# A change to a kernel

A Trainium2 kernel in Tile. Each change is traced through the code before it is run; then its result is given, and at the end why.

## The inputs

From the reference program:

~~~python
kernel_name = 'mk_macaron_d4_jaxref_r8_278f67'
~~~

The reference program's inputs, by name, type and shape:

~~~text
L0_attn_x: float32 [1, 2048, 128]
L0_attn_Wq: float32 [128, 1024]
L0_attn_Wk: float32 [128, 256]
L0_attn_Wv: float32 [128, 256]
L0_attn_Wconv: float32 [1536, 4]
L0_attn_Wa: float32 [128, 16]
L0_attn_Walpha: float32 [128, 16]
L0_attn_Wb: float32 [128, 4]
L0_attn_A_log: float32 [16]
L0_attn_dt_bias: float32 [16]
L0_attn_norm_w: float32 [64]
L0_attn_Wo: float32 [1024, 128]
L0_ffn_router_w: float32 [8, 128]
L0_ffn_router_b: float32 [8]
L0_ffn_expert_w: float32 [8, 128, 128]
L0_ffn_expert_b: float32 [8, 128]
L1_attn_W_in: float32 [128, 384]
L1_attn_b_in: float32 [384]
L1_attn_W_out: float32 [128, 128]
L1_attn_b_out: float32 [128]
L1_ffn_rw1: float32 [128, 128]
L1_ffn_rb1: float32 [128]
L1_ffn_rw2: float32 [128, 8]
L1_ffn_rb2: float32 [8]
L1_ffn_we1: float32 [8, 128, 512]
L1_ffn_be1: float32 [8, 512]
L1_ffn_we2: float32 [8, 512, 128]
L1_ffn_be2: float32 [8, 128]
L2_attn_guidance_trajectories: float32 [64, 128]
L2_ffn_router_gate: float32 [8, 128]
L2_ffn_w_gate: float32 [8, 512, 128]
L2_ffn_router_up: float32 [8, 128]
L2_ffn_w_up: float32 [8, 512, 128]
L2_ffn_router_down: float32 [8, 512]
L2_ffn_w_down: float32 [8, 128, 512]
L3_attn_a: float32 [128]
L3_attn_b: float32 [128]
L3_attn_w_out: float32 [128, 128]
L3_attn_b_out: float32 [128]
L3_ffn_router_w: float32 [128, 16]
L3_ffn_wg_r: float32 [16, 128, 32]
L3_ffn_wu_r: float32 [16, 128, 32]
L3_ffn_wd_r: float32 [16, 32, 128]
L3_ffn_wg_s: float32 [2, 128, 64]
L3_ffn_wu_s: float32 [2, 128, 64]
L3_ffn_wd_s: float32 [2, 64, 128]
~~~

## The kernel

This version passes the check below. Parts that the changes do not touch are left out, as marked.

~~~python
from contextlib import ExitStack
import numpy as np
import concourse.bass as bass
import concourse.tile as tile
# ... lines 5 to 23 stand in the diff
        self.tc, self.nc, self.ins = tc, tc.nc, ins
        nc = self.nc
        self.cpool = ctx.enter_context(tc.tile_pool(name="const", bufs=1))
        self.xnpool = ctx.enter_context(tc.tile_pool(name="xnpool", bufs=2))
        self.x = self.keep("x", [P, T])
        for b in range(NB):
            nc.sync.dma_start(self.x[:, blk(b)], ins["xT"][:, blk(b)])
        c = self.load("c128", [P, C_END])
        d = self.load("c16", [16, D_END])
        self.vec = self.load("vec", [P, V_END])
        self.row = self.keep("row", [P, R_END])
        nc.sync.dma_start(self.row, ins["row"].partition_broadcast(P))
        self.ident = c[:, C_ID : C_ID + P]
        self.upto = c[:, C_M : C_M + P]
# ... lines 38 to 44 stand in the diff
        self.sel16 = d[:, D_S16 : D_S16 + 512].rearrange("p (c m) -> p c m", c=4)
        self.ones = self.keep("ones", [P, P])
        nc.vector.memset(self.ones, 1.0)
        self.avg = self.keep("avg", [P, P])
        nc.vector.memset(self.avg, 1.0 / P)
        self.eps = self.keep("eps", [P, 2])
        nc.vector.memset(self.eps[:, 0:1], 1e-5)
        nc.vector.memset(self.eps[:, 1:2], 1e-6)
    def keep(self, name, shape):
        return self.cpool.tile(shape, F32, tag=name, name=name)
    def load(self, name, shape, pool=None, tag=None):
        t = (pool or self.cpool).tile(shape, F32, tag=tag or name, name=name)
        self.nc.sync.dma_start(t, self.ins[name])
        return t
    def col(self, at):
        return self.vec[:, at : at + 1]
    def layernorm(self):
        nc, tc = self.nc, self.tc
        xn = self.xnpool.tile([P, T], F32, tag="xn", name="xn")
        with tc.tile_pool(name="ln_s", bufs=2) as sp, tc.tile_pool(
            name="ln_p", bufs=3, space=PSUM
        ) as pp:
            var = pp.tile([P, BLK], F32, tag="var", name="ln_var", bufs=1)
            for b in range(NB):
                mean = pp.tile([P, BLK], F32, tag="bc", name="ln_mean")
                nc.tensor.matmul(mean, lhsT=self.avg, rhs=self.x[:, blk(b)], start=True, stop=True)
                nc.vector.tensor_tensor(xn[:, blk(b)], self.x[:, blk(b)], mean, ALU.subtract)
                sq = sp.tile([P, BLK], F32, tag="sq", name="ln_sq")
                nc.scalar.activation(sq, xn[:, blk(b)], AF.Square)
# ... lines 74 to 76 left out
            std = sp.tile([P, BLK], F32, tag="std", name="ln_std", bufs=1)
            nc.scalar.activation(std, var, AF.Sqrt, bias=self.eps[:, 0:1])
            rstd = sp.tile([P, BLK], F32, tag="rstd", name="ln_rstd", bufs=1)
            nc.vector.reciprocal(rstd, std)
            for b in range(NB):
                rb = pp.tile([P, BLK], F32, tag="bc", name="ln_rb")
                at = slice(32 * b, 32 * b + 1)
                nc.tensor.matmul(rb, lhsT=self.ones[at], rhs=rstd[at], start=True, stop=True)
                nc.vector.tensor_tensor(xn[:, blk(b)], xn[:, blk(b)], rb, ALU.mult)
        return xn
    def first_of_max(self, sp, l, E, k):
        nc = self.nc
        mx = sp.tile([P, 4], F32, tag=f"mx{k}", name="rt_mx")
        nc.vector.tensor_reduce(mx, l, AX.X, ALU.max)
        eq = sp.tile([P, 4, E], F32, tag="eq", name="rt_eq")
        nc.vector.tensor_tensor(eq, l, over(mx, E), ALU.is_equal)
        nc.vector.tensor_tensor(
            eq, eq, self.rev[E].unsqueeze(1).to_broadcast([P, 4, E]), ALU.mult
        )
        m2 = sp.tile([P, 4], F32, tag="m2", name="rt_m2")
        nc.vector.tensor_reduce(m2, eq, AX.X, ALU.max)
        oh = sp.tile([P, 4, E], F32, tag=f"oh{k}", name="rt_oh")
        nc.vector.tensor_tensor(oh, eq, over(m2, E), ALU.is_equal)
        return mx, oh
    def router(self, sp, pp, lg, E, mode, bias=None):
        nc = self.nc
        l = sp.tile([P, 4, E], F32, tag="l", name="rt_l")
        if bias is None:
            nc.vector.tensor_copy(l, lg)
        else:
            nc.vector.tensor_tensor(l, lg, bias.unsqueeze(1).to_broadcast([P, 4, E]), ALU.add)
        mx, mask = self.first_of_max(sp, l, E, 1)
        if mode != "top1":
            l2 = sp.tile([P, 4, E], F32, tag="l2", name="rt_l2")
            nc.vector.scalar_tensor_tensor(l2, mask, -BIG, l, ALU.mult, ALU.add)
            _, oh2 = self.first_of_max(sp, l2, E, 2)
            nc.vector.tensor_tensor(mask, mask, oh2, ALU.add)
        ex = sp.tile([P, 4, E], F32, tag="ex", name="rt_ex")
        nc.vector.tensor_tensor(ex, l, over(mx, E), ALU.subtract)
        nc.scalar.activation(ex, ex, AF.Exp)
# ... lines 117 to 119 left out
        if mode == "top2":
            nc.vector.tensor_tensor(ex, ex, mask, ALU.mult)
        nc.vector.tensor_reduce(s, ex, AX.X, ALU.add)
        nc.vector.reciprocal(r, s)
        nc.vector.tensor_tensor(cmb, ex, over(r, E), ALU.mult)
        if mode != "top2":
            nc.vector.tensor_tensor(cmb, cmb, mask, ALU.mult)
        if mode == "top2p":
            nc.vector.tensor_reduce(s, cmb, AX.X, ALU.add)
            nc.vector.tensor_scalar(s, s, 1e-9, None, ALU.add)
            nc.vector.reciprocal(r, s)
            nc.vector.tensor_tensor(cmb, cmb, over(r, E), ALU.mult)
        ct_ps = pp.tile([P, BLK], F32, tag="sm", name="rt_ct_ps")
        for i in range(4):
            nc.tensor.transpose(ct_ps[0:E, i * P : (i + 1) * P], cmb[:, i, :], self.ident)
        ct = sp.tile([E, BLK], F32, tag="ct", name="rt_ct")
        nc.scalar.copy(ct, ct_ps[0:E, :])
        return ct
    def logits(self, pp, src, w, E):
# ... lines 139 to 142 left out
        for i in range(4):
            for k in range(nk):
                self.nc.tensor.matmul(
                    lg[:, i, :], lhsT=src(i, k), rhs=w[k], start=k == 0, stop=k == nk - 1
# ... lines 147 to 152 left out
    def add_to_x(self, b, y, factor):
        xb = self.x[:, blk(b)]
        self.nc.vector.scalar_tensor_tensor(xb, y, factor, xb, ALU.mult, ALU.add)
def blk(b):
    return slice(b * BLK, (b + 1) * BLK)
def tok(b, i):
    return slice(b * BLK + i * P, b * BLK + (i + 1) * P)
def over(a, n):
    return a.unsqueeze(2).to_broadcast([a.shape[0], a.shape[1], n])
def moe_top1(net, w):
    nc, tc = net.nc, net.tc
    xn = net.layernorm()
    with tc.tile_pool(name="f0_s", bufs=2) as sp, tc.tile_pool(name="f0_p", bufs=2, space=PSUM) as pp:
        def route(b):
            lg = net.logits(pp, lambda i, k: xn[:, tok(b, i)], [w["rw0"]], 8)
            return net.router(sp, pp, lg, 8, "top1", net.row[:, R_RB0 : R_RB0 + 8])
        def experts(b, ct):
            y = pp.tile([P, BLK], F32, tag="y", name="f0_y")
            for e in range(8):
                cb = net.spread(pp, net.sel8[:, e, :], ct)
                xs = sp.tile([P, BLK], F32, tag="xs", name="f0_xs", bufs=3)
                nc.vector.tensor_tensor(xs, xn[:, blk(b)], cb, ALU.mult)
# ... lines 175 to 177 left out
        ahead = route(0)
        for b in range(NB):
            ct, ahead = ahead, route(b + 1) if b + 1 < NB else None
            experts(b, ct)
def gated_attention(net, w):
    nc, tc = net.nc, net.tc
    xn = net.layernorm()
    with ExitStack() as ctx:
        kp = ctx.enter_context(tc.tile_pool(name="ga_k", bufs=1))
        sp = ctx.enter_context(tc.tile_pool(name="ga_s", bufs=2))
        pp = ctx.enter_context(tc.tile_pool(name="ga_p", bufs=2, space=PSUM))
        wal = kp.tile([P, 8, 2, 64], F32, tag="wal", name="ga_wal")
# ... lines 190 to 192 left out
        decay = kp.tile([P, 16], F32, tag="decay", name="ga_decay")
        nc.scalar.activation(decay, net.row[:, R_AL : R_AL + 16], AF.Exp)
        nc.vector.tensor_scalar(decay, decay, -1.0, None, ALU.mult)
        halo = kp.tile([P, 12, 3], F32, tag="halo", name="ga_halo")
        nc.vector.memset(halo, 0.0)
        state = kp.tile([P, 2, 4, P], F32, tag="state", name="ga_state")
        diag = kp.tile([P, 2, 4, 2, P], F32, tag="diag", name="ga_diag")
        nc.vector.memset(diag.rearrange("p a b c d -> p (a b c d)"), 0.0)
        def gates(b):
# ... lines 202 to 204 left out
            for i in range(4):
                nc.tensor.matmul(
                    z_ps[:, i, :], lhsT=xn[:, tok(b, i)], rhs=w["wab"], start=True, stop=True
                )
            z = sp.tile([P, 4, 16], F32, tag="z", name="ga_zs")
            dt = net.row[:, R_DT : R_DT + 16].unsqueeze(1).to_broadcast([P, 4, 16])
            nc.vector.tensor_tensor(z, z_ps[:, :, 0:16], dt, ALU.add)
# ... lines 212 to 234 left out
        def conv(b, c, lhsT, out):
            ps = pp.tile([P, BLK], F32, tag="pj", name="ga_proj")
# ... lines 237 to 249 left out
        def projections(b, beta):
# ... lines 251 to 270 left out
            for p in range(2):
# ... lines 272 to 275 left out
                for i in range(4):
                    at = slice(i * P, (i + 1) * P)
# ... lines 278 to 282 left out
            for p in range(2):
# ... lines 284 to 286 left out
                for i in range(4):
                    at = slice(i * P, (i + 1) * P)
# ... lines 289 to 296 left out
        def chunk(b, i, p, q, kt, kv, g):
            first, last = (b, i) == (0, 0), (b, i) == (NB - 1, 3)
            at = slice(i * P, (i + 1) * P)
# ... lines 300 to 331 left out
            for step in range(3):
                s_ps = pp.tile([P, 2, BLK], F32, tag="ds", name="ga_s")
                for h in range(2):
                    half = slice(64 * h, 64 * h + 64)
                    nc.tensor.matmul(
                        s_ps[:, h, :].rearrange("p (r t) -> p r t", r=4),
                        lhsT=kt[half, p, at],
                        rhs=xq[half],
# ... lines 340 to 347 left out
                yield
                u_ps = pp.tile([P, BLK], F32, tag="u", name="ga_u")
                lo = 64 * (step == 2)
# ... lines 351 to 359 left out
                if not first:
                    for r in range(4):
                        nc.tensor.matmul(
                            u_ps[:, r * P : (r + 1) * P],
                            lhsT=diag[:, p, r, int(step == 2), :],
# ... lines 365 to 370 left out
                if step < 2:
                    xq = sp.tile([P, 4, P], F32, tag="xq", name="ga_xq", bufs=4)
                    nc.vector.scalar_tensor_tensor(xq, u3, -0.25, qc, ALU.mult, ALU.add)
                else:
                    nc.scalar.copy(qc, u3)
                yield
            if last:
                return
            kd = sp.tile([P, 8, 64], F32, tag="kd", name="ga_kd")
            for h in range(2):
                nc.gpsimd.tensor_tensor(
                    kd[:, 4 * h : 4 * h + 4, :],
                    kv[:, i, 2 * p + h, 0:64].unsqueeze(1).to_broadcast([P, 4, 64]),
                    e[:, h, :, P - 1 : P].to_broadcast([P, 4, 64]),
# ... lines 385 to 387 left out
            for h in range(2):
                for r in range(4):
                    nc.tensor.matmul(
                        h_ps[64 * h : 64 * h + 64, r * P : (r + 1) * P],
                        lhsT=kd[:, 4 * h + r, :],
# ... lines 393 to 400 left out
            else:
                nc.vector.tensor_tensor(
                    st, st, eg[:, :, P - 1 : P].to_broadcast([P, 4, P]), ALU.mult
                )
                nc.vector.tensor_tensor(st, st, h3, ALU.add)
            for h in range(2):
                half = slice(64 * h, 64 * h + 64)
                nc.scalar.copy(
                    diag[half, p, :, :, half],
                    st[half].rearrange("p r (c d) -> p r c d", c=2),
                )
        def output(b, q):
            m_ps = pp.tile([P, BLK], F32, tag="u", name="ga_ms")
            for i in range(8):
                o = q[:, i // 4, i % 4, :]
                al_ps = pp.tile([P, BLK], F32, tag="pj", name="ga_al")
                nc.tensor.matmul(
                    al_ps,
                    lhsT=wal[:, i].rearrange("p g d -> p (g d)"),
                    rhs=xn[:, blk(b)],
                    start=True,
                    stop=True,
                )
                al = sp.tile([P, BLK], F32, tag="al", name="ga_als")
                nc.scalar.activation(al, al_ps, AF.Sigmoid)
                nc.vector.scalar_tensor_tensor(o, o, 0.125, al, ALU.mult, ALU.mult)
                sq = sp.tile([P, BLK], F32, tag="sq", name="ga_osq")
                nc.scalar.activation(sq, o, AF.Square)
                nc.tensor.matmul(
                    m_ps[0:16, :], lhsT=net.sela[:, i, :], rhs=sq, start=i == 0, stop=i == 7
                )
            ms = sp.tile([16, BLK], F32, tag="kn", name="ga_rms", bufs=1)
            nc.scalar.activation(ms, m_ps[0:16, :], AF.Sqrt, bias=net.eps[0:16, 1:2], scale=1.0 / 64)
            mr = sp.tile([16, BLK], F32, tag="kr", name="ga_rrms", bufs=1)
            nc.vector.reciprocal(mr, ms)
            y = pp.tile([P, BLK], F32, tag="u", name="ga_y")
            for i in range(8):
                rb = pp.tile([P, BLK], F32, tag="pj", name="ga_rb")
                nc.tensor.matmul(rb, lhsT=net.selb[:, i, :], rhs=mr, start=True, stop=True)
                on = sp.tile([P, BLK], F32, tag="al", name="ga_on")
                nc.vector.scalar_tensor_tensor(
                    on, q[:, i // 4, i % 4, :], net.col(V_NW), rb, ALU.mult, ALU.mult
                )
                nc.tensor.matmul(y, lhsT=w["wo"][:, i, :], rhs=on, start=i == 0, stop=i == 7)
            nc.vector.tensor_tensor(net.x[:, blk(b)], y, net.x[:, blk(b)], ALU.add)
        def prepare(b):
            g, beta = gates(b)
            return g, projections(b, beta)
        ahead = prepare(0)
        for b in range(NB):
            (g, (q, kt, kv)), ahead = ahead, None
            for i in range(4):
                both = [chunk(b, i, p, q, kt, kv, g) for p in range(2)]
                while both:
                    both = [s for s in both if next(s, both) is not both]
            if b + 1 < NB:
                ahead = prepare(b + 1)
            output(b, q)
def moe_silu(net, w):
    nc, tc = net.nc, net.tc
    xn = net.layernorm()
    with tc.tile_pool(name="f1_s", bufs=2) as sp, tc.tile_pool(name="f1_p", bufs=2, space=PSUM) as pp:
        def route(b):
            r_ps = pp.tile([P, BLK], F32, tag="sm", name="f1_r_ps")
            nc.tensor.matmul(r_ps, lhsT=w["rw1"], rhs=xn[:, blk(b)], start=True, stop=True)
            r1 = sp.tile([P, BLK], F32, tag="r1", name="f1_r1")
            nc.scalar.activation(r1, r_ps, AF.Silu, bias=net.col(V_RB1))
            lg = net.logits(pp, lambda i, k: r1[:, i * P : (i + 1) * P], [w["rw2"]], 8)
            return net.router(sp, pp, lg, 8, "top2", net.row[:, R_RB2 : R_RB2 + 8])
        def experts(b, ct):
# ... lines 471 to 480 left out
            before = None
            for e in range(8):
# ... lines 483 to 485 left out
                for c in range(4):
                    h_ps = pp.tile([P, BLK], F32, tag="h", name="f1_h_ps")
                    nc.tensor.matmul(
                        h_ps,
                        lhsT=w["we1"][:, e, c * P : (c + 1) * P],
                        rhs=xn[:, blk(b)],
# ... lines 492 to 494 left out
                    nc.scalar.activation(h[:, c, :], h_ps, AF.Silu, bias=net.col(V_BE1 + 4 * e + c))
                    nc.vector.tensor_tensor(hs[:, c, :], h[:, c, :], cb, ALU.mult)
                if before is not None:
                    second(*before)
                before = e, hs
            second(*before)
            nc.tensor.matmul(y, lhsT=w["be2"], rhs=ct, start=False, stop=True)
            t = sp.tile([P, BLK], F32, tag="t", name="f1_t")
            nc.vector.tensor_tensor(t, y, xn[:, blk(b)], ALU.add)
            net.add_to_x(b, t, 0.5)
        ahead = route(0)
# ... lines 506 to 640 stand in the diff
    with tc.tile_pool(name="f2_s", bufs=2) as sp, tc.tile_pool(name="f2_p", bufs=2, space=PSUM) as pp:
        def route(b):
            cts = []
            for name in ("rg2", "ru2"):
                lg = net.logits(pp, lambda i, k: xn[:, tok(b, i)], [w[name]], 8)
                ct = net.router(sp, pp, lg, 8, "top2")
                cts.append(ct)
            return cts
        def mixed(b, ct, wt):
            xs = sp.tile([P, 8, BLK], F32, tag="xs", name="f2_xs")
            for e in range(8):
                cb = net.spread(pp, net.sel8[:, e, :], ct)
                nc.vector.tensor_tensor(xs[:, e, :], xn[:, blk(b)], cb, ALU.mult)
            for c in range(4):
                ps = pp.tile([P, BLK], F32, tag="h", name="f2_h")
                for e in range(8):
                    nc.tensor.matmul(
                        ps,
# ... lines 659 to 663 left out
                yield c, ps
        def inner(b, cts):
            mid = sp.tile([P, 4, BLK], F32, tag="mid", name="f2_mid")
            for c, ps in mixed(b, cts[0], w["wg2"]):
                nc.scalar.activation(mid[:, c, :], ps, AF.Silu)
            for c, ps in mixed(b, cts[1], w["wu2"]):
                nc.vector.tensor_tensor(mid[:, c, :], mid[:, c, :], ps, ALU.mult)
            return mid
        def route_down(mid):
            lg = net.logits(
                pp, lambda i, k: mid[:, k, i * P : (i + 1) * P], [w["rd2"][:, k, :] for k in range(4)], 8
# ... lines 675 to 692 left out
        ahead, before = route(0), None
        for b in range(NB):
            cts, ahead = ahead, route(b + 1) if b + 1 < NB else None
            mid = inner(b, cts)
            if before is not None:
                down(*before)
            before = b, mid, route_down(mid)
        down(*before)
def guided_attention(net, w):
    nc, tc = net.nc, net.tc
    xn = net.layernorm()
    with ExitStack() as ctx:
        kp = ctx.enter_context(tc.tile_pool(name="g_k", bufs=1))
        sp = ctx.enter_context(tc.tile_pool(name="g_s", bufs=2))
        pp = ctx.enter_context(tc.tile_pool(name="g_p", bufs=2, space=PSUM))
        def keep(name, shape):
            return kp.tile(shape, F32, tag=name, name=f"g_{name}")
        gt = w["gt"]
        gsq = keep("gsq", [64, P])
        nc.vector.tensor_tensor(gsq, gt, gt, ALU.mult)
        gn = keep("gn", [64, 1])
        nc.vector.tensor_reduce(gn, gsq, AX.X, ALU.add)
# ... lines 715 to 718 left out
        nc.vector.reciprocal(gr, gn)
        gu = keep("gu", [64, P])
        nc.vector.tensor_scalar(gu, gt, gr, None, ALU.mult)
        gu_ps = pp.tile([P, BLK], F32, tag="a", name="g_gu_ps")
        nc.tensor.transpose(gu_ps[:, 0:64], gu, net.ident[0:64, 0:64])
        gut = keep("gut", [P, 64])
        nc.scalar.copy(gut, gu_ps[:, 0:64])
        dt = keep("dt", [P, T])
        nc.vector.tensor_tensor(dt[:, 0 : T - 1], xn[:, 1:T], xn[:, 0 : T - 1], ALU.subtract)
        nc.vector.memset(dt[:, T - 1 : T], 0.0)
        dn = keep("dn", [P, NT, P])
        mag = keep("mag", [P, NT])
        an = keep("an", [P, NT])
        def length(out, b):
            sq = sp.tile([P, 4, P], F32, tag="sq", name="g_sq")
            d = dn[:, 4 * b : 4 * b + 4, :]
            nc.gpsimd.tensor_tensor(sq, d, d, ALU.mult)
            nc.vector.tensor_reduce(out[:, 4 * b : 4 * b + 4], sq, AX.X, ALU.add)
        for b in range(NB):
            ps = pp.tile([P, BLK], F32, tag="a", name="g_d_ps")
            for i in range(4):
                nc.tensor.transpose(ps[:, i * P : (i + 1) * P], dt[:, tok(b, i)], net.ident)
            nc.scalar.copy(dn[:, 4 * b : 4 * b + 4, :], ps.rearrange("p (i d) -> p i d", i=4))
# ... lines 742 to 744 left out
        valid = keep("valid", [P, NT])
        nc.vector.tensor_scalar(valid, mag, 1e-6, None, ALU.is_gt)
        safe = keep("safe", [P, NT])
        nc.vector.tensor_tensor(safe, mag, valid, ALU.mult)
        rv = keep("rv", [P, NT])
        nc.vector.tensor_scalar(rv, valid, -1.0, 1.0, ALU.mult, ALU.add)
        nc.vector.tensor_tensor(safe, safe, rv, ALU.add)
        nc.vector.reciprocal(rv, safe)
        nc.vector.tensor_tensor(rv, rv, valid, ALU.mult)
        for b in range(NB):
            d = dn[:, 4 * b : 4 * b + 4, :]
# ... lines 756 to 760 left out
        rs = keep("rs", [P, NT])
        nc.vector.reciprocal(rs, an)
        nc.vector.tensor_tensor(rs, rs, rv, ALU.mult)
        mw = keep("mw", [P, NT])
        nc.scalar.activation(mw, mag, AF.Tanh, scale=2.0)
        mwb = keep("mwb", [P, NT, P])
        nc.gpsimd.tensor_copy(mwb, over(mw, P))
        bl = keep("bl", [P, NT, P])
        for b in range(NB):
            at = slice(4 * b, 4 * b + 4)
# ... lines 771 to 773 left out
            for i in range(4):
                nc.tensor.matmul(s_ps[:, i, :], lhsT=dt[:, tok(b, i)], rhs=gut, start=True, stop=True)
            sm = sp.tile([P, 4, 64], F32, tag="sm", name="g_sm")
            nc.vector.tensor_tensor(sm, s_ps, over(rs[:, at], 64), ALU.mult)
            m = sp.tile([P, 4], F32, tag="m", name="g_m")
            nc.vector.tensor_reduce(m, sm, AX.X, ALU.max)
            nc.vector.tensor_tensor(sm, sm, over(m, 64), ALU.subtract)
            nc.scalar.activation(sm, sm, AF.Exp, scale=2.0)
            nc.vector.tensor_reduce(m, sm, AX.X, ALU.add)
            r = sp.tile([P, 4], F32, tag="r", name="g_r")
            nc.vector.reciprocal(r, m)
            nc.vector.tensor_tensor(sm, sm, over(r, 64), ALU.mult)
            w_ps = pp.tile([P, BLK], F32, tag="a", name="g_w_ps")
            for i in range(4):
                nc.tensor.transpose(w_ps[0:64, i * P : (i + 1) * P], sm[:, i, :], net.ident)
            wt = sp.tile([64, BLK], F32, tag="wt", name="g_wt")
            nc.scalar.copy(wt, w_ps[0:64, :])
            i_ps = pp.tile([P, BLK], F32, tag="b", name="g_i_ps").rearrange("p (i d) -> p i d", i=4)
            for i in range(4):
                nc.tensor.matmul(
                    i_ps[:, i, :], lhsT=wt[:, i * P : (i + 1) * P], rhs=gt, start=True, stop=True
                )
            t = sp.tile([P, 4, P], F32, tag="t", name="g_t")
            nc.vector.tensor_scalar(t, dn[:, at, :], 0.6, None, ALU.mult)
            nc.vector.scalar_tensor_tensor(t, i_ps, 0.4, t, ALU.mult, ALU.add)
            nc.vector.tensor_tensor(bl[:, at, :], t, over(mw[:, at], P), ALU.mult)
        for b in range(NB):
            sums = []
            for name, src in (("num", bl), ("den", mwb)):
                ps = pp.tile([P, BLK], F32, tag=name, name=f"g_{name}")
                for i in range(4):
                    n = 4 * b + i
                    out = ps[:, i * P : (i + 1) * P]
                    nc.tensor.matmul(
                        out, lhsT=src[:, n, :], rhs=net.band[:, int(n > 0), :], start=True, stop=n == 0
                    )
                    if n > 0:
                        nc.tensor.matmul(
                            out,
                            lhsT=src[:, n - 1, :],
# ... lines 814 to 817 left out
                sums.append(ps)
            ws = sp.tile([P, BLK], F32, tag="ws", name="g_ws")
            nc.vector.tensor_scalar(ws, sums[1], 1e-8, None, ALU.max)
            wr = sp.tile([P, BLK], F32, tag="wr", name="g_wr")
            nc.vector.reciprocal(wr, ws)
            nc.vector.tensor_tensor(wr, sums[0], wr, ALU.mult)
            xb = net.x[:, blk(b)]
            nc.vector.tensor_tensor(xb, xb, wr, ALU.add)
def moe_glu(net, w):
    nc, tc = net.nc, net.tc
    xn = net.layernorm()
    with tc.tile_pool(name="f3_s", bufs=2) as sp, tc.tile_pool(name="f3_p", bufs=2, space=PSUM) as pp:
        def route(b):
            lg = net.logits(pp, lambda i, k: xn[:, tok(b, i)], [w["rw3"]], 16)
            return net.router(sp, pp, lg, 16, "top2p")
        def experts(b, ct):
            y = pp.tile([P, BLK], F32, tag="y", name="f3_y", bufs=1)
            for c in range(5):
                c = (c + 4) % 5
                at = slice(c * P, (c + 1) * P)
                g_ps = pp.tile([P, BLK], F32, tag="g", name="f3_g", bufs=2)
                nc.tensor.matmul(g_ps, lhsT=w["wg3"][:, at], rhs=xn[:, blk(b)], start=True, stop=True)
                u_ps = pp.tile([P, BLK], F32, tag="u", name="f3_u", bufs=1)
                nc.tensor.matmul(u_ps, lhsT=w["wu3"][:, at], rhs=xn[:, blk(b)], start=True, stop=True)
                h = sp.tile([P, BLK], F32, tag="h", name="f3_h", bufs=3)
# ... lines 843 to 847 left out
                nc.tensor.matmul(y, lhsT=w["wd3"][:, c, :], rhs=h, start=c == 4, stop=c == 3)
            net.add_to_x(b, y, 0.5)
        ahead = route(0)
        for b in range(NB):
            ct, ahead = ahead, route(b + 1) if b + 1 < NB else None
            experts(b, ct)
def ssm(net, w):
    nc, tc = net.nc, net.tc
    xn = net.layernorm()
    with tc.tile_pool(name="ss_s", bufs=2) as sp, tc.tile_pool(name="ss_p", bufs=2, space=PSUM) as pp:
        ah = sp.tile([P, 1], F32, tag="ah", name="ss_ah")
        nc.scalar.activation(ah, net.col(V_A), AF.Tanh)
        rate = sp.tile([P, BLK], F32, tag="rate", name="ss_rate")
        nc.vector.tensor_copy(rate, ah.to_broadcast([P, BLK]))
        y = sp.tile([P, T], F32, tag="y", name="ss_y", bufs=1)
        for b in range(NB):
            bx = sp.tile([P, BLK], F32, tag="bx", name="ss_bx")
            nc.vector.tensor_scalar(bx, xn[:, blk(b)], net.col(V_B), None, ALU.mult)
            start = y[:, b * BLK - 1 : b * BLK] if b else 0.0
            nc.vector.tensor_tensor_scan(y[:, blk(b)], rate, bx, start, ALU.mult, ALU.add)
            o = pp.tile([P, BLK], F32, tag="o", name="ss_o")
            nc.tensor.matmul(o, lhsT=w["wout3"], rhs=y[:, blk(b)], start=True, stop=True)
            xb = net.x[:, blk(b)]
            nc.vector.scalar_tensor_tensor(xb, o, net.col(V_B3), xb, ALU.add, ALU.add)
_SHAPES = {
    "xT": (P, T), "c128": (P, C_END), "c16": (16, D_END), "vec": (P, V_END), "row": (R_END,),
# ... lines 874 to 880 stand in the diff
}
class Weights(dict):
    def __init__(self, net, pool, names):
        super().__init__()
        self.net, self.pool = net, pool
        for name in names:
            self[name] = net.load(name, list(_SHAPES[name]), pool)
    def large(self, pool, names):
        for name in names:
            self[name] = self.net.load(name, list(_SHAPES[name]), pool, tag="large")
@with_exitstack
def macaron_kernel(ctx: ExitStack, tc: tile.TileContext, ins, out):
    nc = tc.nc
    net = Net(ctx, tc, ins)
    w = Weights(net, net.cpool, ["rw0", "w0", "eb0"])
    with tc.tile_pool(name="w_l0", bufs=1) as wp:
        w0 = Weights(net, wp, ["wab", "walpha", "wq", "wk", "wv", "wo"])
        moe_top1(net, w)
# ... lines 899 to 912 stand in the diff
    guided_attention(net, w)
    moe_linear(net, w)
    moe_glu(net, w)
    ssm(net, w)
    moe_glu(net, w)
    for b in range(NB):
        nc.sync.dma_start(out[:, blk(b)], net.x[:, blk(b)])
def _constants():
    f = np.float32
    i = np.arange(P)
    c = np.zeros((P, C_END), f)
    c[:, C_ID : C_ID + P] = np.eye(P)
    c[:, C_M : C_M + P] = i[:, None] <= i[None, :]
    c[:, C_U : C_U + P] = i[:, None] > i[None, :]
    for k, (first, shift) in enumerate(((True, 0), (False, 0), (False, P))):
        d, s = i[:, None] - shift, i[None, :]
        n = np.minimum(s, 8) if first else np.full_like(s, 8)
        j = d - (s - n)
        lin = np.where(n > 1, f(0.1) + f(0.9) * j.astype(f) / np.maximum(n - 1, 1).astype(f), f(0.1))
        c[:, C_PT + k * P : C_PT + (k + 1) * P] = np.where((j >= 0) & (d < s), lin, 0.0)
# ... lines 933 to 939 stand in the diff
    r = np.arange(16)[:, None]
    for k in range(8):
        d[:, D_SB + k * P : D_SB + (k + 1) * P] = r == 2 * k + half[None, :]
        d[:, D_S8 + k * P : D_S8 + (k + 1) * P] = r == k
    for k in range(4):
        d[:, D_S16 + k * P : D_S16 + (k + 1) * P] = r == 4 * k + i[None, :] // 32
    return c, d
def _head_pad(a):
    lead = a.shape[:-1]
    out = np.zeros(lead + (4, 4, 32), a.dtype)
    out[..., 0:8] = a.reshape(lead + (4, 4, 8))
    return out.reshape(lead + (4, P))
def _layout(t):
    a = {}
    a["xT"] = t["L0_attn_x"][0].T
    a["c128"], a["c16"] = _constants()
    a["rw0"] = t["L0_ffn_router_w"].T
    a["w0"] = t["L0_ffn_expert_w"].transpose(2, 0, 1)
    a["eb0"] = t["L0_ffn_expert_b"]
    heads = lambda m: m.reshape(m.shape[0], 2, 2, 4, 64).transpose(0, 1, 3, 2, 4).reshape(-1, 8, P)
    a["wq"] = heads(t["L0_attn_Wq"])
    a["wk"] = t["L0_attn_Wk"].reshape(P, 2, P)
    a["wv"] = t["L0_attn_Wv"].reshape(P, 2, P)
    a["wab"] = np.concatenate([t["L0_attn_Wa"], t["L0_attn_Wb"]], axis=1)
    a["walpha"] = t["L0_attn_Walpha"].reshape(P, 2, 2, 4).transpose(0, 1, 3, 2).reshape(P, 16)
    a["wo"] = heads(t["L0_attn_Wo"].T).transpose(2, 1, 0)
    a["rw1"], a["rw2"] = t["L1_ffn_rw1"], t["L1_ffn_rw2"]
# ... lines 967 to 974 stand in the diff
    a["wu2"] = t["L2_ffn_w_up"].transpose(2, 0, 1)
    a["wd2"] = t["L2_ffn_w_down"].transpose(2, 0, 1).reshape(4, P, 8, P).transpose(1, 0, 2, 3)
    a["gt"] = t["L2_attn_guidance_trajectories"]
    a["rw3"] = t["L3_ffn_router_w"]
    both = lambda r, s: np.concatenate(
        [t[r].transpose(1, 0, 2).reshape(P, 512), t[s].transpose(1, 0, 2).reshape(P, P)], axis=1
    )
    a["wg3"] = both("L3_ffn_wg_r", "L3_ffn_wg_s")
    a["wu3"] = both("L3_ffn_wu_r", "L3_ffn_wu_s")
    a["wd3"] = np.concatenate(
# ... lines 985 to 993 stand in the diff
    )
# ... lines 995 to 1009 stand in the diff
    import concourse.bacc as _bacc
    from concourse.bass_utils import run_bass_kernel_spmd as _run
    laid = _layout({k: np.asarray(v) for k, v in inputs.items()})
    nc = _bacc.Bacc("TRN2", target_bir_lowering=False, num_devices=1)
    arrays, args = {}, {}
    for name, shape in _SHAPES.items():
        a = np.ascontiguousarray(laid[name])
        assert a.shape == shape, (name, a.shape, shape)
        arrays[f"in_{name}_dram"] = a
        args[name] = nc.dram_tensor(
            f"in_{name}_dram", a.shape, mybir.dt.from_np(a.dtype), kind="ExternalInput"
        ).ap()
    out = nc.dram_tensor("out_0_dram", (P, T), F32, kind="ExternalOutput").ap()
# ... lines 1023 to 1025 left out
    return np.ascontiguousarray(r.results[0]["out_0_dram"].T)[None]
~~~

## The check

Each version is built for the chip and then run in the instruction-level simulator with its race detector on. The run must end, and the outputs must be finite and agree with the reference within bounds. A version can fail by a data race, a semaphore race, a deadlock, NaN or inf, wrong values, a read of memory that it has not written, or a refusal by the build. The simulator fills memory that was never written with NaN and refuses most reads of bytes that still belong to an earlier tile. Tile gives a tile its slot at its first write; tiles of one tag take their slots in the order in which the code first writes them, while other ready work may be reordered; a deadlock over slots is found when the kernel is built. The race detector takes semaphore waits and drains, with what follows from them, as order. Queue order serves between TensorE's matmuls and transposes, except in the row-tile case below; on another engine it does not order a compute instruction's write after an earlier compute instruction's read, whatever the distance. It also counts as data races, when nothing orders them, two engines on one PSUM bank and 32-partition quadrant, reads included; two matmuls from different row tiles of one tiling mode into one bank and quadrant; and two Pool instructions in which different Q7 cores both read or both write the same 16 partitions, the cores being counted from each operand's start partition. A wait on an engine's compute instruction covers its earlier compute instructions. Most reads of SBUF or PSUM bytes last written under another tensor's name are refused, padding included.

## Change 1, to the kernel above

~~~diff
--- before.py
+++ after.py
@@ -5,19 +5,21 @@
 from concourse import bass_utils, mybir
 from concourse._compat import with_exitstack
 F32 = mybir.dt.float32
+BF16 = mybir.dt.bfloat16
 AF = mybir.ActivationFunctionType
 ALU = mybir.AluOpType
 AX = mybir.AxisListType
 PSUM = bass.MemoryType.PSUM
+DRAM = bass.MemoryType.DRAM
 P = 128
 T = 2048
 NT = T // P
 BLK = 512
 NB = T // BLK
 BIG = 3.0e38
-C_ID, C_M, C_U, C_PT, C_SA, C_DB, C_R8, C_R16, C_END = 0, 128, 256, 384, 768, 896, 1024, 1032, 1048
+C_ID, C_M, C_U, C_PT, C_SA, C_R8, C_R16, C_END = 0, 128, 256, 384, 768, 896, 904, 920
 D_SB, D_S8, D_S16, D_END = 0, 1024, 2048, 2560
-V_RB1, V_BE1, V_BQ, V_BK, V_BO, V_CW, V_NW, V_A, V_B, V_B3, V_END = 0, 1, 33, 37, 41, 42, 90, 91, 92, 93, 94
+V_RB1, V_BE1, V_BQ, V_BK, V_BO, V_CW, V_NW, V_A, V_B, V_B3, V_END = 0, 1, 33, 34, 35, 36, 84, 85, 86, 87, 88
 R_RB0, R_RB2, R_DT, R_AL, R_BV, R_END = 0, 8, 16, 32, 48, 560
 class Net:
     def __init__(self, ctx, tc, ins):
@@ -38,7 +40,6 @@
         self.after = c[:, C_U : C_U + P]
         self.band = c[:, C_PT : C_PT + 3 * P].rearrange("p (k s) -> p k s", k=3)
         self.sela = c[:, C_SA : C_SA + P].rearrange("p (i r) -> p i r", i=8)
-        self.denb = c[:, C_DB : C_DB + P]
         self.rev = {8: c[:, C_R8 : C_R8 + 8], 16: c[:, C_R16 : C_R16 + 16]}
         self.selb = d[:, D_SB : D_SB + 1024].rearrange("p (i m) -> p i m", i=8)
         self.sel8 = d[0:8, D_S8 : D_S8 + 1024].rearrange("p (e m) -> p e m", e=8)
@@ -506,135 +507,185 @@
         for b in range(NB):
             ct, ahead = ahead, route(b + 1) if b + 1 < NB else None
             experts(b, ct)
+def split3(nc, pool, out, src, name):
+    n = src.shape[-1]
+    rest = pool.tile([src.shape[0], n], F32, tag=f"{name}_r", name=f"{name}_r")
+    nc.vector.tensor_copy(out[:, 0], src)
+    nc.vector.tensor_tensor(rest, src, out[:, 0], ALU.subtract)
+    nc.vector.tensor_copy(out[:, 1], rest)
+    nc.vector.tensor_tensor(out[:, 2], rest, out[:, 1], ALU.subtract)
 def full_attention(net, w):
     nc, tc = net.nc, net.tc
     xn = net.layernorm()
     scale = 8.0**-0.5
+    K, KS = 72, 75
+    units = [(g, b) for g in range(4) for b in range(NB)]
     with ExitStack() as ctx:
+        dp = ctx.enter_context(tc.tile_pool(name="fa_d", bufs=1, space=DRAM))
         kp = ctx.enter_context(tc.tile_pool(name="fa_k", bufs=1))
         sp = ctx.enter_context(tc.tile_pool(name="fa_s", bufs=2))
         pp = ctx.enter_context(tc.tile_pool(name="fa_p", bufs=1, space=PSUM))
-        mpads = []
-        for k in range(2):
-            m = kp.tile([P, NT, 4, 32], F32, tag=f"mpad{k}", name=f"fa_mpad{k}")
-            nc.gpsimd.memset(m.rearrange("p n j c -> p (n j c)"), 0.0)
-            mpads.append(m)
-        made = {}
-        def misc(name):
-            return pp.tile([P, BLK], F32, tag="misc", name=name)
-        def scores(name):
-            return pp.tile([P, 2, BLK], F32, tag="s", name=name, bufs=3)
-        def prepare(g):
-            q = sp.tile([P, T], F32, tag="q", name="fa_q")
-            k = sp.tile([P, T], F32, tag="k", name="fa_k")
+        qd = dp.tile([3, P, T], BF16, name="fa_qd")
+        kd = dp.tile([3, P, T], BF16, name="fa_kd")
+        dd = dp.tile([16, T], F32, name="fa_dd")
+        one = kp.tile([3, BLK], BF16, name="fa_one")
+        nc.vector.memset(one, 1.0)
+        o_all = kp.tile([P, T], F32, name="fa_o")
+        def narrow(name):
+            return pp.tile([P, BLK], F32, tag="n", name=name, bufs=3)
+        def project():
+            for b in range(NB):
+                for s, d in ((1, kd), (0, qd)):
+                    ps = narrow("fa_qk_ps")
+                    nc.tensor.matmul(ps, lhsT=w["wqk"][:, s, :], rhs=xn[:, blk(b)], start=True, stop=True)
+                    f = sp.tile([P, BLK], F32, tag="f", name="fa_f")
+                    nc.scalar.activation(
+                        f, ps, AF.Identity, bias=net.col(V_BK if s else V_BQ)
+                    )
+                    if not s:
+                        nc.scalar.mul(f, f, scale)
+                    parts = sp.tile([P, 3, BLK], BF16, tag="parts", name="fa_parts")
+                    split3(nc, sp, parts, f, "fa_f")
+                    nc.sync.dma_start(d[:, :, blk(b)].rearrange("i p t -> p i t"), parts)
+        stacks, values_of, shifted = {}, {}, {}
+        def load_keys(g):
+            ks = sp.tile([KS, 4, T], BF16, tag="ks", name="fa_ks")
+            stacks[g] = ks
+            heads = slice(4 * g, 4 * g + 4)
+            for j in range(3):
+                rows = kd[j].rearrange("(f h) t -> f h t", h=16)[:, heads, :]
+                for i in range(3):
+                    at = 24 * j + 8 * i
+                    nc.sync.dma_start(ks[at : at + 8], rows)
+            nc.sync.dma_start(
+                ks[K:KS].rearrange("p h (b t) -> p (h b) t", b=NB),
+                one.unsqueeze(1).to_broadcast([3, 4 * NB, BLK]),
+            )
+        def values(g):
             v = sp.tile([P, NT, P], F32, tag="v", name="fa_v")
-            made[g] = q, k, v
+            values_of[g] = v
             for b in range(NB):
-                ps = misc("fa_q_ps")
-                nc.tensor.matmul(ps, lhsT=w["wqkv"][:, 0, g, :], rhs=xn[:, blk(b)], start=True, stop=True)
-                nc.vector.tensor_scalar(q[:, blk(b)], ps, net.col(V_BQ + g), scale, ALU.add, ALU.mult)
-                yield
-                ps = misc("fa_k_ps")
-                nc.tensor.matmul(ps, lhsT=w["wqkv"][:, 1, g, :], rhs=xn[:, blk(b)], start=True, stop=True)
-                nc.vector.tensor_scalar(k[:, blk(b)], ps, net.col(V_BK + g), None, ALU.add)
-                yield
-                ps = misc("fa_v_ps").rearrange("p (i c) -> p i c", i=4)
+                ps = narrow("fa_v_ps").rearrange("p (i c) -> p i c", i=4)
                 for i in range(4):
                     nc.tensor.matmul(
-                        ps[:, i, :], lhsT=xn[:, tok(b, i)], rhs=w["wqkv"][:, 2, g, :], start=True, stop=True
+                        ps[:, i, :], lhsT=xn[:, tok(b, i)], rhs=w["wv1"][:, g, :], start=True, stop=True
                     )
                 bv = net.row[:, R_BV + g * P : R_BV + (g + 1) * P]
                 nc.vector.tensor_tensor(
                     v[:, 4 * b : 4 * b + 4, :], ps, bv.unsqueeze(1).to_broadcast([P, 4, P]), ALU.add
                 )
                 yield
-            mx = sp.tile([P, NT, 4, NB], F32, tag="mx", name="fa_mx")
-            for n in range(NT):
-                for b in range(NB):
-                    pss = [scores("fa_s1") for _ in range(2)]
-                    for j in range(4):
-                        at = slice(32 * j, 32 * j + 8)
+        def maxima(g, b):
+            if b == 0:
+                load_keys(g)
+            qs = sp.tile([KS, 4, BLK], BF16, tag="qs", name="fa_qs", bufs=4)
+            shifted[g, b] = qs
+            rows = qd.rearrange("i (f h) t -> (i f) h t", h=16)
+            for j in range(3):
+                nc.sync.dma_start(qs[24 * j : 24 * j + 24], rows[:, 4 * g : 4 * g + 4, blk(b)])
+            ks = stacks[g]
+            mx = sp.tile([P, 4, 4, NB], F32, tag="mx", name="fa_mx")
+            for h in range(4):
+                for i in range(4):
+                    for c in range(NB):
+                        s1 = narrow("fa_s1")
                         nc.tensor.matmul(
-                            pss[j // 2][:, j % 2, :],
-                            lhsT=q[at, n * P : (n + 1) * P],
-                            rhs=k[at, blk(b)],
+                            s1,
+                            lhsT=qs[0:K, h, i * P : (i + 1) * P],
+                            rhs=ks[0:K, h, blk(c)],
                             start=True,
                             stop=True,
                         )
-                    for j in (0, 2):
-                        nc.vector.tensor_reduce(mx[:, n, j : j + 2, b], pss[j // 2], AX.X, ALU.max)
-                    yield
-            mpad = mpads[g % 2]
-            nc.vector.tensor_reduce(mpad[:, :, :, 8], mx, AX.X, ALU.max, negate=True)
-            for b in range(NB):
-                ps = misc("fa_m_ps")
-                for i in range(4):
-                    nc.tensor.transpose(
-                        ps[:, i * P : (i + 1) * P],
-                        mpad[:, 4 * b + i].rearrange("p j c -> p (j c)"),
-                        net.ident,
-                    )
-                nc.vector.tensor_tensor(q[:, blk(b)], q[:, blk(b)], ps, ALU.add)
-                yield
-        def attend(g):
-            q, k, v = made.pop(g)
-            for b in range(NB):
-                av = pp.tile([P, BLK], F32, tag="av", name="fa_av")
-                def values(n, exs):
-                    for j in range(4):
-                        at = slice(32 * j, 32 * j + 32)
+                        nc.vector.tensor_reduce(mx[:, h, i, c : c + 1], s1, AX.X, ALU.max)
+                        if c == 1:
+                            yield
+                    if (h, i) != (3, 3):
+                        yield
+            nm = sp.tile([P, 16], F32, tag="nm", name="fa_nm")
+            nc.vector.tensor_reduce(
+                nm, mx.rearrange("p h i c -> p (h i) c"), AX.X, ALU.max, negate=True
+            )
+            ps = narrow("fa_m_ps")[0:16, 0:P]
+            nc.tensor.transpose(ps, nm, net.ident)
+            sh = sp.tile([16, 3, P], BF16, tag="sh", name="fa_sh")
+            split3(nc, sp, sh, ps, "fa_sh")
+            for j in range(3):
+                for h in range(4):
+                    nc.sync.dma_start(
+                        qs[K + j : K + j + 1, h, :].rearrange("o (i c) -> o i c", c=P),
+                        sh[4 * h : 4 * h + 4, j, :],
+                    )
+            yield
+        def weighted(g, b):
+            ks, qs, v = stacks[g], shifted.pop((g, b)), values_of[g]
+            av = pp.tile([P, BLK], F32, tag="av", name="fa_av")
+            def sums(n, exs):
+                for j in range(4):
+                    at = slice(32 * j, 32 * j + 32)
+                    nc.tensor.matmul(
+                        av[at],
+                        lhsT=v[:, n, at],
+                        rhs=exs[j // 2][:, j % 2, :],
+                        start=n == 0,
+                        stop=n == NT - 1,
+                    )
+            before = None
+            for n in range(NT):
+                exs = []
+                for half in range(2):
+                    s2 = pp.tile([P, 2, BLK], F32, tag="w", name="fa_s2", bufs=2)
+                    for j in range(2):
+                        h = 2 * half + j
                         nc.tensor.matmul(
-                            av[at],
-                            lhsT=v[:, n, at],
-                            rhs=exs[j // 2][:, j % 2, :],
-                            start=n == 0,
-                            stop=n == NT - 1,
-                        )
-                before = None
-                for n in range(NT):
-                    exs = []
-                    pss = [scores("fa_s2") for _ in range(2)]
-                    for j in range(4):
-                        at = slice(32 * j, 32 * j + 9)
-                        nc.tensor.matmul(
-                            pss[j // 2][:, j % 2, :],
-                            lhsT=k[at, n * P : (n + 1) * P],
-                            rhs=q[at, blk(b)],
+                            s2[:, j, :],
+                            lhsT=ks[:, h, n * P : (n + 1) * P],
+                            rhs=qs[:, h, :],
                             start=True,
                             stop=True,
                         )
-                    for ps in pss:
-                        ex = sp.tile([P, 2, BLK], F32, tag="ex", name="fa_ex", bufs=5)
-                        nc.scalar.activation(ex, ps, AF.Exp)
-                        exs.append(ex)
-                    if before is not None:
-                        values(*before)
-                    before = n, exs
-                    yield
-                values(*before)
-                avs = sp.tile([P, BLK], F32, tag="avs", name="fa_avs")
-                nc.scalar.copy(avs, av)
-                dn = misc("fa_dn")
-                nc.tensor.matmul(dn, lhsT=net.denb, rhs=avs, start=True, stop=True)
-                rd = sp.tile([P, BLK], F32, tag="rd", name="fa_rd")
-                nc.vector.reciprocal(rd, dn)
-                nc.vector.tensor_tensor(avs, avs, rd, ALU.mult)
-                y = misc("fa_y")
-                nc.tensor.matmul(y, lhsT=w["wout1"][:, g, :], rhs=avs, start=True, stop=True)
-                xb = net.x[:, blk(b)]
-                if g == 0:
-                    nc.vector.scalar_tensor_tensor(xb, y, net.col(V_BO), xb, ALU.add, ALU.add)
-                else:
-                    nc.vector.tensor_tensor(xb, y, xb, ALU.add)
-        for _ in prepare(0):
+                    ex = sp.tile([P, 2, BLK], F32, tag="ex", name="fa_ex", bufs=4)
+                    nc.scalar.activation(ex, s2, AF.Exp)
+                    exs.append(ex)
+                    if half == 0:
+                        yield
+                if before is not None:
+                    sums(*before)
+                before = n, exs
+                yield
+            sums(*before)
+            avs = sp.tile([P, BLK], F32, tag="avs", name="fa_avs")
+            nc.scalar.copy(avs, av)
+            for j in range(4):
+                h = 4 * g + j
+                nc.sync.dma_start(o_all[8 * h : 8 * h + 8, blk(b)], avs[32 * j : 32 * j + 8])
+                nc.sync.dma_start(dd[h : h + 1, blk(b)], avs[32 * j + 8 : 32 * j + 9])
+        def output(b):
+            den = sp.tile([P, BLK], F32, tag="den", name="fa_den")
+            nc.sync.dma_start(
+                den, dd[:, blk(b)].unsqueeze(1).to_broadcast([16, 8, BLK])
+            )
+            nc.vector.reciprocal(den, den)
+            nc.vector.tensor_tensor(den, o_all[:, blk(b)], den, ALU.mult)
+            y = narrow("fa_y")
+            nc.tensor.matmul(y, lhsT=w["wout1"], rhs=den, start=True, stop=True)
+            xb = net.x[:, blk(b)]
+            nc.vector.scalar_tensor_tensor(xb, y, net.col(V_BO), xb, ALU.add, ALU.add)
+        def first_pass():
+            for g, b in units:
+                if b == NB - 1 and g < 3:
+                    yield from values(g + 1)
+                yield from maxima(g, b)
+        project()
+        for _ in values(0):
             pass
-        for g in range(4):
-            ahead = prepare(g + 1) if g < 3 else iter(())
-            for _ in attend(g):
+        ahead = first_pass()
+        for _ in range(32 + 6):
+            next(ahead)
+        for g, b in units:
+            for _ in weighted(g, b):
                 next(ahead, None)
-                next(ahead, None)
-            for _ in ahead:
-                pass
+            if g == 3:
+                output(b)
 def moe_linear(net, w):
     nc, tc = net.nc, net.tc
     xn = net.layernorm()
@@ -874,7 +925,7 @@
     "rw0": (P, 8), "w0": (P, 8, P), "eb0": (8, P),
     "wq": (P, 8, P), "wk": (P, 2, P), "wv": (P, 2, P), "wab": (P, 20), "walpha": (P, 16), "wo": (P, 8, P),
     "rw1": (P, P), "rw2": (P, 8), "we1": (P, 8, 512), "we2": (P, 8, 4, P), "be2": (8, P),
-    "wqkv": (P, 3, 4, P), "wout1": (P, 4, P),
+    "wqk": (P, 2, P), "wv1": (P, 4, P), "wout1": (P, P),
     "rg2": (P, 8), "ru2": (P, 8), "rd2": (P, 4, 8), "wg2": (P, 8, 512), "wu2": (P, 8, 512), "wd2": (P, 4, 8, P),
     "gt": (64, P),
     "rw3": (P, 16), "wg3": (P, 640), "wu3": (P, 640), "wd3": (P, 5, P), "wout3": (P, P),
@@ -899,14 +950,14 @@
         gated_attention(net, w0)
     small = ctx.enter_context(tc.tile_pool(name="w_small", bufs=1))
     w.update(Weights(net, small, ["rw1", "rw2", "be2"]))
-    large = ctx.enter_context(tc.tile_pool(name="w_large", bufs=3))
+    large = ctx.enter_context(tc.tile_pool(name="w_large", bufs=2))
     w.large(large, ["we1", "we2"])
-    rest = ["wqkv", "wout1", "rg2", "ru2", "rd2", "gt", "rw3", "wg3", "wu3", "wd3", "wout3"]
+    rest = ["wqk", "wv1", "wout1", "rg2", "ru2", "rd2", "gt", "rw3", "wg3", "wu3", "wd3", "wout3"]
     w.update(Weights(net, small, rest))
-    w.large(large, ["wg2"])
     moe_top1(net, w)
     moe_silu(net, w)
     full_attention(net, w)
+    w.update(Weights(net, ctx.enter_context(tc.tile_pool(name="w_gate", bufs=1)), ["wg2"]))
     moe_silu(net, w)
     w.large(large, ["wu2", "wd2"])
     moe_linear(net, w)
@@ -933,7 +984,6 @@
     half = i // 64
     for k in range(8):
         c[:, C_SA + 16 * k : C_SA + 16 * k + 16] = np.arange(16)[None, :] == 2 * k + half[:, None]
-    c[:, C_DB : C_DB + P] = i[:, None] == 32 * (i[None, :] // 32) + 8
     c[:, C_R8 : C_R8 + 8] = 8 - np.arange(8)
     c[:, C_R16 : C_R16 + 16] = 16 - np.arange(16)
     d = np.zeros((16, D_END), f)
@@ -967,8 +1017,11 @@
     a["we1"] = t["L1_ffn_we1"].transpose(1, 0, 2)
     a["we2"] = t["L1_ffn_we2"].reshape(8, 4, P, P).transpose(2, 0, 1, 3)
     a["be2"] = t["L1_ffn_be2"]
-    a["wqkv"] = _head_pad(t["L1_attn_W_in"].reshape(P, 3, P))
-    a["wout1"] = _head_pad(t["L1_attn_W_out"].T).transpose(2, 1, 0)
+    swap = lambda m: m.reshape(m.shape[:-1] + (16, 8)).swapaxes(-1, -2).reshape(m.shape)
+    w_in = t["L1_attn_W_in"].reshape(P, 3, P)
+    a["wqk"] = swap(w_in[:, 0:2])
+    a["wv1"] = _head_pad(w_in[:, 2])
+    a["wout1"] = t["L1_attn_W_out"]
     a["rg2"], a["ru2"] = t["L2_ffn_router_gate"].T, t["L2_ffn_router_up"].T
     a["rd2"] = t["L2_ffn_router_down"].T.reshape(4, P, 8).transpose(1, 0, 2)
     a["wg2"] = t["L2_ffn_w_gate"].transpose(2, 0, 1)
@@ -985,9 +1038,10 @@
         [t["L3_ffn_wd_r"].reshape(4, P, P), t["L3_ffn_wd_s"].reshape(1, P, P)]
     ).transpose(1, 0, 2)
     a["wout3"] = t["L3_attn_w_out"].T
-    b_in = _head_pad(t["L1_attn_b_in"].reshape(3, P)).reshape(3, 4, 4, 32)
-    b_in[1:, :, :, 8] = 1.0
-    b_in = b_in.reshape(3, 4, P)
+    b_in = t["L1_attn_b_in"].reshape(3, P)
+    b_qk = swap(b_in[0:2])
+    b_v = _head_pad(b_in[2]).reshape(4, 4, 32)
+    b_v[:, :, 8] = 1.0
     cw = t["L0_attn_Wconv"]
     cw = np.concatenate(
         [heads(cw[:1024].T).transpose(1, 2, 0), cw[1024:].reshape(4, P, 4)]
@@ -995,15 +1049,15 @@
     col = np.zeros((P, V_END), np.float32)
     col[:, V_RB1] = t["L1_ffn_rb1"]
     col[:, V_BE1 : V_BE1 + 32] = t["L1_ffn_be1"].reshape(32, P).T
-    col[:, V_BQ : V_BQ + 4] = b_in[0].T
-    col[:, V_BK : V_BK + 4] = b_in[1].T
+    col[:, V_BQ] = b_qk[0]
+    col[:, V_BK] = b_qk[1]
     col[:, V_BO] = t["L1_attn_b_out"]
     col[:, V_CW : V_CW + 48] = cw.transpose(1, 0, 2).reshape(P, 48)
     col[:, V_NW] = np.tile(t["L0_attn_norm_w"], 2)
     col[:, V_A], col[:, V_B], col[:, V_B3] = t["L3_attn_a"], t["L3_attn_b"], t["L3_attn_b_out"]
     a["vec"] = col
     a["row"] = np.concatenate(
-        [t["L0_ffn_router_b"], t["L1_ffn_rb2"], t["L0_attn_dt_bias"], t["L0_attn_A_log"], b_in[2].reshape(512)]
+        [t["L0_ffn_router_b"], t["L1_ffn_rb2"], t["L0_attn_dt_bias"], t["L0_attn_A_log"], b_v.reshape(512)]
     )
     return a
 def kernel(**inputs):
~~~

### Trace

1. Hunks in order.
   - Header: `BF16` and `DRAM` added; `C_DB` dropped, C_R8/C_R16/C_END now 896/904/920; V_BQ..V_END now 33, 34, 35, 36, 84, 85, 86, 87, 88.
   - `Net`: `denb` dropped.
   - `split3`: new; three bf16 parts of an fp32 source.
   - `full_attention`: rewritten. DRAM tiles `qd`, `kd`, `dd`; SBUF tags f, parts, ks, v, qs, mx, nm, sh, ex, avs, den; PSUM tags n (3), w (2), av (1); generators `values`, `maxima`, `weighted`, `first_pass`, paced by `next(ahead, None)`.
   - `_SHAPES` and `_layout`: `wqk`, `wv1`, `wout1`, swapped biases.
   - `macaron_kernel`: w_large from 3 to 2 slots; `wg2` loaded after attention from a new pool.

2. Constants. C_SA takes 768..896, then 8 columns, then 16, ending at 920. In vec, 33+1+1+1 gives V_CW=36, plus 48 gives 84. These agree. `denb` has no remaining printed user, since the denominator now goes through `dd`.

3. Layout. `swap` makes the column index f*16+h. `kd[j].rearrange("(f h) t -> f h t", h=16)` and `qd.rearrange("i (f h) t -> (i f) h t", h=16)` undo exactly that. Rows 24j+8i+f of `ks` hold part j of k; rows 24j+8i+f of `qs` hold part i of q. The 72 products cover all nine part pairs. `one` in rows 72..74 times three parts of the negated maximum adds the shift. The old `wout1` contracted the first axis of W_out, and the new one is W_out itself, with input row 8h+f, matching `o_all[8 * h : 8 * h + 8]`. `b_v[:, :, 8] = 1.0` supplies the denominator row `32*j+8`. The algebra holds.

4. Operands. In `split3` with `ps`, `rest = src - out[:, 0]` has one PSUM input, the other in SBUF; its outputs are in SBUF, so the Trainium skill's PSUM write rule on narrow dtypes is not touched. The copies between layouts whose shapes differ (`sh[4*h:4*h+4, j, :]` into a `[1, 4, P]` view, and `dd` broadcast into `den`) have equal element counts, 512 and 65536. The skill does not say how the builder matches those ranks; the printed lines give no conflict.

5. PSUM: n takes 3 banks, w 2×2, av 1; total 8. It fits. The four `av` column tiles write separate quadrants.

6. SBUF, in bytes per partition during attention. Const: 8192+3680+10240+352+2240+512+512+32+32+4096+512 = 30400. xn 2×8192 = 16384. Small weights 13600. Large 2×16384 = 32768. `one`+`o_all` = 9216. sp: f 4096, parts 6144, fa_f_r 4096, ks 32768, v 16384, qs 16384, mx 512, nm 128, sh 1536, fa_sh_r 1024, ex 16384, avs 4096, den 4096 = 107648. Sum 210016, against about 208 KiB, the figure the Trainium skill gives as usable. It fits by about 2,800. Moving `wg2` after attention is what makes room.

7. Large slots: `we1` and `we2` fill two; `wu2`, `wd2` follow the second `moe_silu`, whose reads come earlier in program order. No slot cycle appears there.

8. Pacing: does `maxima` finish each unit before `weighted` reads it? Yields in `maxima`: `if c == 1: yield` gives 16; `if (h, i) != (3, 3): yield` gives 15; the last `yield`, after the `sh` DMAs, gives 1. Total 32. `values` yields once per b: 4. `weighted` yields at half 0 and at the end of each n: 2×16 = 32, and each is followed by one `next(ahead, None)`.

9. Start: `for _ in range(32 + 6): next(ahead)` takes 38 steps. Before weighted on unit k, 38+32k steps have been taken. Unit k is complete at step 32(k+1) plus 4 for every `values` call already made; `if b == NB - 1 and g < 3` makes these at units 3, 7 and 11, before that unit's `maxima`.
   - k=0: needs 32, has 38.
   - k=3: needs 128+4 = 132, has 134.
   - k=4: needs 164, has 166.
   - k=6: needs 228, has 230.
   - k=7: needs 256+8 = 264, has 262. Short by 2.
   - k=11: needs 384+12 = 396, has 390. Short by 6.
   - k=15: needs 512+12 = 524, has 518. Short by 6.

10. Is a shortfall of 2 at k=7 harmful, or only idle yields? Unit 7 starts after 228 steps; `values(2)` uses 229..232; `maxima` uses 233..264. Step 262 is its 30th yield, after (h, i) = (3, 2). Still unwritten in the program are the (3,3) reductions, `nm`, `split3` into `sh`, and the twelve DMAs into `qs[K + j : K + j + 1, h, :]`. `shifted[g, b] = qs` was set at the start of `maxima`, so `shifted.pop((g, b))` succeeds and Python raises nothing.

11. What does weighted(1, 3) read first? For n=0, half 0: `lhsT=ks[:, h, ...]`, `rhs=qs[:, h, :]`, all 75 partitions, h=0 and 1; then a yield brings step 263. Half 1 reads h=2 and 3; only the yield after that brings step 264, where the DMAs to rows 72..74 are traced. So four matmuls read rows 72, 73 and 74 of this `qs` before any write to them. Could Tile make the read wait for the later write? Its dependencies follow program order: the DMA comes after the read as a write-after-read, which holds the DMA back rather than the matmul.

12. What are those bytes? `qs` has bufs=4 and unit 7 is its eighth tile, so its slot was held by an earlier `qs`; rows 72..74 carry that tile's shift, written under another tile. The new tile's first DMAs write rows 0..71 only. The read is of another tile's data, which the simulator refuses. A finite wrong shift would come only if the read were let through.

13. Other slots, briefly. `ks` for g=2 is first written at unit 8, after weighted on units 0..3 is traced; `v` for g=2 at unit 7, after unit 3's reads. `dd` and `o_all` rows for all 16 heads of a b are written before `output(b)`, which runs only at g=3 after that b. These close.

14. Weighing. Constants, layout, PSUM and SBUF totals close; the rank-changing DMAs leave a small chance of refusal. The pacing shortfall is fixed by the Python counts and present on every schedule: at unit 7 four matmuls take three rows of `qs` still holding an older tile. The forecast is a refused read of another tile's bytes.

Verdict before the run: it reads memory that it has not written, or goes out of bounds (chance of passing: 4 in 100).

### Result

The version read memory that it had not written, or went out of bounds.

~~~text
RuntimeError: Attempt to read data for sbuf tensor fa_qs_8878 (id: 1263) accessed memory that's potentially conflicting with
  - fa_qs_6987 (line 581, id: 1104)
~~~

## Trying a fix

Steps 9 to 12 found this fault: fa_qs_8878, read by `weighted`, fits unit 7's `qs`, and fa_qs_6987 fits unit 3's in the same slot of four. The lead must cover 32 steps plus three `values` calls of four: 44, also for units 11 and 15.

~~~diff
--- before.py
+++ after.py
@@ -680,5 +680,5 @@
             pass
         ahead = first_pass()
-        for _ in range(32 + 6):
+        for _ in range(32 + 12):
             next(ahead)
         for g, b in units:
~~~

Before unit k, 44+32k steps are taken: 268 against 264 at unit 7, 396 against 396 at unit 11, 524 against 524 at unit 15. The larger lead still starts each new `qs`, `ks` and `v` after the last traced read of its slot's older tile, and adds no tile or byte. What remains is a fault hidden in the later pass or in the bf16 split's accuracy, which seems less likely. Chance of passing: 85 in 100.

The patched version passed the check.

The run confirms that a lead of 44 steps gives every unit its shift before `weighted` reads it; the patched version was not run on a chip. It cures the fault and writes no synchronisation by hand: the DMAs of the shift are now traced before the matmuls that read it, so Tile orders those matmuls after them. It gives up a little interleaving: six more steps are traced before the first `weighted`. Units 11 to 15 have no steps to spare, so another `yield` in `maxima` or `values` would need a recount. No other printed place needs mending.

## Why change 1 failed

The rule is from the check: most reads of bytes that still belong to an earlier tile are refused, as this one was. Dependencies follow program order, so a write traced after the read cannot supply it. Before the change, `for _ in ahead:` ran all of `prepare(g + 1)` before the next `attend` began, so no count of steps mattered. By the code a chip would be harmed: those matmuls would use an older shift for some keys only, so the weights come out wrong (not run).

The trace in hindsight. Steps 8 to 12 decided it, and their counts hold. The shortfall also covers units 8 to 10 and 12 to 14, which step 9 does not list. Step 11 relied on dependencies following program order, and the message and the passing run agree with that. Since the failing run reached the simulator, the build accepted the space total of step 6 and the rank-changing copies left open in step 4; the patched version's pass shows their values right as well.

To carry over. When Python generators interleave two passes by counted steps, count every yield, including those of a helper spliced in by `yield from`, and compare steps taken with steps needed at each unit, past the last extra helper call as well as the first.
